# Pool-side gating of the indirect record scatters and block stores

A Trainium2 kernel in raw Bass, reviewed for correctness before it was run.

## The reference

~~~python
import numpy as np
import jax
import jax.numpy as jnp
def _softmax(x, axis=-1):
    return jax.nn.softmax(x, axis=axis)
def _gelu(x):
    return jax.nn.gelu(x, approximate=True)
def _silu(x):
    return jax.nn.silu(x)
def _sigmoid(x):
    return jax.nn.sigmoid(x)
def _layernorm(x, axis=-1, eps=1e-05):
    m = jnp.mean(x, axis=axis, keepdims=True)
    v = jnp.var(x, axis=axis, keepdims=True)
    return (x - m) / jnp.sqrt(v + eps)
def _scatter_add(tgt, idx, src, axis=0):
    return tgt.at[idx].add(src)
def _segment_sum(src, seg, n):
    return jax.ops.segment_sum(src, seg, n)
kernel_name = 'mk_audio_tower_d1_tok_audfeat1024_r4_dab1db'
def setup_inputs(seed: int=0):
    np.random.seed(seed)
    _w = jnp.asarray
    def _rec_inputs():
        import jax
        import jax.numpy as jnp
        _rk = jax.random.key(seed)
        x = -0.000125008 + 0.999885 * jax.random.normal(jax.random.fold_in(_rk, 1), (16, 128, 750), jnp.float32)
        return x
    x = _rec_inputs()
    def _L0_tok_setup():
        import jax, jax.numpy as jnp
        import numpy as np
        from jax import lax
        ALPHA = 0.1
        B, C_IN, T, D_MODEL = (32, 128, 512, 256)
        def _ewma_scan(xt):
            def step(carry, xi):
                carry = ALPHA * xi + (1.0 - ALPHA) * carry
                return (carry, carry)
            _, ys = lax.scan(step, xt[0], xt[1:])
            return jnp.concatenate([xt[:1], ys], axis=0)
        key = jax.random.key(seed)
        k_x, k_w, k_b = jax.random.split(key, 3)
        x = jax.random.normal(k_x, (B, C_IN, T), dtype=jnp.float32)
        bound = 1.0 / np.sqrt(C_IN)
        W = jax.random.uniform(k_w, (D_MODEL, C_IN), dtype=jnp.float32, minval=-bound, maxval=bound)
        b = jax.random.uniform(k_b, (D_MODEL,), dtype=jnp.float32, minval=-bound, maxval=bound)
        return {'x': x, 'W': W, 'b': b}
    _L0_tok_all = _L0_tok_setup()
    _L0_tok_in = {k: v for k, v in _L0_tok_all.items() if k in ('W', 'b')}
    del _L0_tok_all
    def _L0_attn_setup():
        import jax, jax.numpy as jnp
        import numpy as np
        DEPTH = 2
        DIM = 256
        SDIM = 64
        B = 64
        S = 64
        EPS = 1e-05
        def _run_selective_scan(x, Wd, bd, Wi, bi, A_log, Wo, bo):
            delta = jax.nn.softplus(jnp.einsum('bsd,dn->bsn', x, Wd) + bd)
            u = jnp.einsum('bsd,dn->bsn', x, Wi) + bi
            decay = jnp.exp(-delta * jax.nn.softplus(A_log))
            drive = delta * u
            def step(h, t):
                d, g = t
                h = d * h + g
                return (h, h)
            h0 = jnp.zeros((x.shape[0], Wd.shape[1]), x.dtype)
            final, hs = jax.lax.scan(step, h0, (decay.swapaxes(0, 1), drive.swapaxes(0, 1)))
            hs = hs.swapaxes(0, 1)
            y = jnp.einsum('bsn,nd->bsd', hs, Wo) + bo
            return (y, final)
        def _reference_tuple_inner(shot_embeddings, Wd, bd, Wi, bi, A_log, Wo, bo, Ws, bs, gamma, beta):
            hidden = shot_embeddings
            class_state = None
            for l in range(Wd.shape[0]):
                hidden, state = _run_selective_scan(hidden, Wd[l], bd[l], Wi[l], bi[l], A_log[l], Wo[l], bo[l])
                class_state = jnp.einsum('bn,nd->bd', state, Ws[l]) + bs[l]
                hidden = hidden + class_state[:, None, :]
            pooled = class_state + hidden.mean(axis=1)
            mu = pooled.mean(axis=-1, keepdims=True)
            var = pooled.var(axis=-1, keepdims=True)
            class_repr = (pooled - mu) / jnp.sqrt(var + EPS) * gamma + beta
            return (class_repr, hidden)
        key = jax.random.key(seed)
        ks = jax.random.split(key, 10)
        sc = 0.02
        return {'shot_embeddings': jax.random.normal(ks[0], (B, S, DIM), jnp.float32), 'Wd': jax.random.normal(ks[1], (DEPTH, DIM, SDIM), jnp.float32) * sc, 'bd': jnp.zeros((DEPTH, SDIM), jnp.float32), 'Wi': jax.random.normal(ks[2], (DEPTH, DIM, SDIM), jnp.float32) * sc, 'bi': jnp.zeros((DEPTH, SDIM), jnp.float32), 'A_log': jax.random.normal(ks[3], (DEPTH, SDIM), jnp.float32), 'Wo': jax.random.normal(ks[4], (DEPTH, SDIM, DIM), jnp.float32) * sc, 'bo': jnp.zeros((DEPTH, DIM), jnp.float32), 'Ws': jax.random.normal(ks[5], (DEPTH, SDIM, DIM), jnp.float32) * sc, 'bs': jnp.zeros((DEPTH, DIM), jnp.float32), 'gamma': jnp.ones((DIM,), jnp.float32), 'beta': jnp.zeros((DIM,), jnp.float32)}
    _L0_attn_all = _L0_attn_setup()
    _L0_attn_in = {k: v for k, v in _L0_attn_all.items() if k in ('Wd', 'bd', 'Wi', 'bi', 'A_log', 'Wo', 'bo', 'Ws', 'bs', 'gamma', 'beta')}
    del _L0_attn_all
    def _L0_ffn_setup():
        import jax, jax.numpy as jnp
        import numpy as np
        E = 16
        G = 4
        EPG = E // G
        K = 4
        TOPK_GROUP = 2
        PER_GROUP_K = K // TOPK_GROUP
        def _route(xf, router_w, correction_bias):
            S = xf.shape[0]
            logits = xf @ router_w.T
            scores = jax.nn.sigmoid(logits)
            sb = scores + correction_bias
            grp_top = jax.lax.top_k(sb.reshape(S, G, EPG), PER_GROUP_K)[0]
            group_scores = grp_top.sum(axis=-1)
            _, group_idx = jax.lax.top_k(group_scores, TOPK_GROUP)
            group_mask = jnp.zeros((S, G), sb.dtype).at[jnp.arange(S)[:, None], group_idx].set(1.0)
            score_mask = jnp.broadcast_to(group_mask[:, :, None], (S, G, EPG)).reshape(S, E)
            masked = jnp.where(score_mask > 0, sb, -jnp.inf)
            _, topk_idx = jax.lax.top_k(masked, K)
            w = jnp.take_along_axis(scores, topk_idx, axis=1)
            w = w / (w.sum(axis=-1, keepdims=True) + 1e-20)
            return (topk_idx, w, scores)
        key = jax.random.key(seed)
        ks = jax.random.split(key, 9)
        B, T, C, H, HS = (2, 256, 256, 64, 512)
        std = 0.02
        return {'x': jax.random.normal(ks[0], (B, T, C), jnp.float32), 'router_w': jax.random.normal(ks[1], (E, C), jnp.float32) * std, 'correction_bias': jnp.zeros((E,), jnp.float32), 'gate_w': jax.random.normal(ks[2], (E, C, H), jnp.float32) * std, 'up_w': jax.random.normal(ks[3], (E, C, H), jnp.float32) * std, 'down_w': jax.random.normal(ks[4], (E, H, C), jnp.float32) * std, 'shared_gate_w': jax.random.normal(ks[5], (HS, C), jnp.float32) * std, 'shared_up_w': jax.random.normal(ks[6], (HS, C), jnp.float32) * std, 'shared_down_w': jax.random.normal(ks[7], (C, HS), jnp.float32) * std}
    _L0_ffn_all = _L0_ffn_setup()
    _L0_ffn_in = {k: v for k, v in _L0_ffn_all.items() if k in ('router_w', 'correction_bias', 'gate_w', 'up_w', 'down_w', 'shared_gate_w', 'shared_up_w', 'shared_down_w')}
    del _L0_ffn_all
    return {'x': x, 'L0_tok_W': _L0_tok_in['W'], 'L0_tok_b': _L0_tok_in['b'], 'L0_attn_Wd': _L0_attn_in['Wd'], 'L0_attn_bd': _L0_attn_in['bd'], 'L0_attn_Wi': _L0_attn_in['Wi'], 'L0_attn_bi': _L0_attn_in['bi'], 'L0_attn_A_log': _L0_attn_in['A_log'], 'L0_attn_Wo': _L0_attn_in['Wo'], 'L0_attn_bo': _L0_attn_in['bo'], 'L0_attn_Ws': _L0_attn_in['Ws'], 'L0_attn_bs': _L0_attn_in['bs'], 'L0_attn_gamma': _L0_attn_in['gamma'], 'L0_attn_beta': _L0_attn_in['beta'], 'L0_ffn_router_w': _L0_ffn_in['router_w'], 'L0_ffn_correction_bias': _L0_ffn_in['correction_bias'], 'L0_ffn_gate_w': _L0_ffn_in['gate_w'], 'L0_ffn_up_w': _L0_ffn_in['up_w'], 'L0_ffn_down_w': _L0_ffn_in['down_w'], 'L0_ffn_shared_gate_w': _L0_ffn_in['shared_gate_w'], 'L0_ffn_shared_up_w': _L0_ffn_in['shared_up_w'], 'L0_ffn_shared_down_w': _L0_ffn_in['shared_down_w']}
def reference(x, L0_tok_W, L0_tok_b, L0_attn_Wd, L0_attn_bd, L0_attn_Wi, L0_attn_bi, L0_attn_A_log, L0_attn_Wo, L0_attn_bo, L0_attn_Ws, L0_attn_bs, L0_attn_gamma, L0_attn_beta, L0_ffn_router_w, L0_ffn_correction_bias, L0_ffn_gate_w, L0_ffn_up_w, L0_ffn_down_w, L0_ffn_shared_gate_w, L0_ffn_shared_up_w, L0_ffn_shared_down_w):
    import jax
    import jax.numpy as jnp
    def _L0_tok_ref(x, W, b):
        import jax, jax.numpy as jnp
        import numpy as np
        from jax import lax
        ALPHA = 0.1
        B, C_IN, T, D_MODEL = (32, 128, 512, 256)
        def _ewma_scan(xt):
            def step(carry, xi):
                carry = ALPHA * xi + (1.0 - ALPHA) * carry
                return (carry, carry)
            _, ys = lax.scan(step, xt[0], xt[1:])
            return jnp.concatenate([xt[:1], ys], axis=0)
        xp = jnp.transpose(x, (0, 2, 1))
        xt = jnp.moveaxis(xp, 1, 0)
        fwd = _ewma_scan(xt)
        bwd = _ewma_scan(xt[::-1])[::-1]
        ewma = jnp.moveaxis((fwd + bwd) * 0.5, 0, 1)
        return jnp.einsum('btc,dc->btd', ewma, W) + b
    def _L0_attn_ref(shot_embeddings, Wd, bd, Wi, bi, A_log, Wo, bo, Ws, bs, gamma, beta):
        import jax, jax.numpy as jnp
        import numpy as np
        DEPTH = 2
        DIM = 256
        SDIM = 64
        B = 64
        S = 64
        EPS = 1e-05
        def _run_selective_scan(x, Wd, bd, Wi, bi, A_log, Wo, bo):
            delta = jax.nn.softplus(jnp.einsum('bsd,dn->bsn', x, Wd) + bd)
            u = jnp.einsum('bsd,dn->bsn', x, Wi) + bi
            decay = jnp.exp(-delta * jax.nn.softplus(A_log))
            drive = delta * u
            def step(h, t):
                d, g = t
                h = d * h + g
                return (h, h)
            h0 = jnp.zeros((x.shape[0], Wd.shape[1]), x.dtype)
            final, hs = jax.lax.scan(step, h0, (decay.swapaxes(0, 1), drive.swapaxes(0, 1)))
            hs = hs.swapaxes(0, 1)
            y = jnp.einsum('bsn,nd->bsd', hs, Wo) + bo
            return (y, final)
        def _reference_tuple_inner(shot_embeddings, Wd, bd, Wi, bi, A_log, Wo, bo, Ws, bs, gamma, beta):
            hidden = shot_embeddings
            class_state = None
            for l in range(Wd.shape[0]):
                hidden, state = _run_selective_scan(hidden, Wd[l], bd[l], Wi[l], bi[l], A_log[l], Wo[l], bo[l])
                class_state = jnp.einsum('bn,nd->bd', state, Ws[l]) + bs[l]
                hidden = hidden + class_state[:, None, :]
            pooled = class_state + hidden.mean(axis=1)
            mu = pooled.mean(axis=-1, keepdims=True)
            var = pooled.var(axis=-1, keepdims=True)
            class_repr = (pooled - mu) / jnp.sqrt(var + EPS) * gamma + beta
            return (class_repr, hidden)
        return _reference_tuple_inner(shot_embeddings, Wd, bd, Wi, bi, A_log, Wo, bo, Ws, bs, gamma, beta)[1]
    def _L0_ffn_ref(x, router_w, correction_bias, gate_w, up_w, down_w, shared_gate_w, shared_up_w, shared_down_w):
        import jax, jax.numpy as jnp
        import numpy as np
        E = 16
        G = 4
        EPG = E // G
        K = 4
        TOPK_GROUP = 2
        PER_GROUP_K = K // TOPK_GROUP
        def _route(xf, router_w, correction_bias):
            S = xf.shape[0]
            logits = xf @ router_w.T
            scores = jax.nn.sigmoid(logits)
            sb = scores + correction_bias
            grp_top = jax.lax.top_k(sb.reshape(S, G, EPG), PER_GROUP_K)[0]
            group_scores = grp_top.sum(axis=-1)
            _, group_idx = jax.lax.top_k(group_scores, TOPK_GROUP)
            group_mask = jnp.zeros((S, G), sb.dtype).at[jnp.arange(S)[:, None], group_idx].set(1.0)
            score_mask = jnp.broadcast_to(group_mask[:, :, None], (S, G, EPG)).reshape(S, E)
            masked = jnp.where(score_mask > 0, sb, -jnp.inf)
            _, topk_idx = jax.lax.top_k(masked, K)
            w = jnp.take_along_axis(scores, topk_idx, axis=1)
            w = w / (w.sum(axis=-1, keepdims=True) + 1e-20)
            return (topk_idx, w, scores)
        B, T, C = x.shape
        S = B * T
        xf = x.reshape(S, C)
        sg = xf @ shared_gate_w.T
        su = xf @ shared_up_w.T
        shared_out = jax.nn.silu(sg) * su @ shared_down_w.T
        topk_idx, w, _scores = _route(xf, router_w, correction_bias)
        combine = jnp.zeros((S, E), xf.dtype).at[jnp.arange(S)[:, None], topk_idx].add(w)
        g = jnp.einsum('sc,ech->esh', xf, gate_w)
        u = jnp.einsum('sc,ech->esh', xf, up_w)
        h = jax.nn.silu(g) * u
        hw = h * combine.T[:, :, None]
        routed = jnp.einsum('esh,ehc->sc', hw, down_w)
        return (shared_out + routed).reshape(B, T, C)
    h = _L0_tok_ref(x, L0_tok_W, L0_tok_b)
    h = h + _L0_attn_ref(_layernorm(h, axis=-1), L0_attn_Wd, L0_attn_bd, L0_attn_Wi, L0_attn_bi, L0_attn_A_log, L0_attn_Wo, L0_attn_bo, L0_attn_Ws, L0_attn_bs, L0_attn_gamma, L0_attn_beta)
    h = h + _L0_ffn_ref(_layernorm(h, axis=-1), L0_ffn_router_w, L0_ffn_correction_bias, L0_ffn_gate_w, L0_ffn_up_w, L0_ffn_down_w, L0_ffn_shared_gate_w, L0_ffn_shared_up_w, L0_ffn_shared_down_w)
    return h
_drawn_inputs = setup_inputs
def setup_inputs(seed=0):
    import zlib
    import numpy as np
    out = dict(_drawn_inputs(seed))
    spreads = {'L0_attn_bd': (0.0, 0.8),
     'L0_attn_bi': (0.0, 0.1),
     'L0_attn_bo': (0.0, 0.1),
     'L0_attn_bs': (0.0, 0.1),
     'L0_attn_gamma': (1.0, 0.2),
     'L0_attn_beta': (0.0, 0.1),
     'L0_ffn_correction_bias': (0.0, 0.376)}
    factors = {'L0_ffn_router_w': 3.581, 'L0_ffn_up_w': 2.707, 'L0_ffn_down_w': 2.709}
    for name, (base, spread) in spreads.items():
        noise = np.random.default_rng([zlib.crc32(name.encode()), seed]).standard_normal(out[name].shape)
        drawn = base * np.exp(spread * noise) if base else spread * noise
        out[name] = jnp.asarray(drawn.astype(out[name].dtype))
    for name, factor in factors.items():
        out[name] = (out[name] * factor).astype(out[name].dtype)
    return out
~~~

## The kernel before

This version passed the check below.

Parts that the change does not touch are left out, as marked.

~~~python
from contextlib import ExitStack
import concourse.bass as bass
from concourse import mybir
F32 = mybir.dt.float32
F32R = mybir.dt.float32r
I32 = mybir.dt.int32
U32 = mybir.dt.uint32
ALU = mybir.AluOpType
ACT = mybir.ActivationFunctionType
AX = mybir.AxisListType
CHAIN = {
    0.0: [(1, "ewma", 0), (0, "y", (1, 0))],
    0.5: [(0, "y", (1, 1))],
    1.0: [(0, "logit", 0)],
    2.0: [(0, "ln2_stats", 1)],
    2.5: [(1, "load", 1)],
    3.5: [(0, "ln2_norm", 1)],
    4.0: [(1, "ewma", 1), (1, "tok", 0), (1, "tok", 1)],
    4.5: [(1, "ln1_stats", 0)],
    5.0: [(0, "x2t", (1, 0)), (0, "x2t", (1, 1)), (1, "tok", 2)],
    5.5: [(0, "y", (2, 0)), (1, "spread", 0)],
    6.0: [(1, "tok", 3), (0, "logit", 1)],
# ... lines 23 to 59 left out
PREPARE = {
# ... lines 61 to 76 left out
CLASSES = ((0, 1), (0, 2), (0, 3), (1, 2), (1, 3), (2, 3))
def audio_tower_kernel(nc, x, tok_w, tok_b, wd, bd, wi, bi, a_log, wo, bo, ws, bs, router_w, corr_bias,
                       gate_w, up_w, down_w, sh_gate_w, sh_up_w, sh_down_w, out):
    B, C, T = x.shape
    D = tok_w.shape[0]
    N = wd.shape[2]
    E, _, H = gate_w.shape
    HS = sh_gate_w.shape[0]
    P = 128
    NP = B // 2
    TT = 500
    NT = 2 * T // TT
    TP = 125
    SUB = TT // TP
    NJ = NT * SUB
    KD = D // P
    M = HS // P
    MR = E * H // P
    NG, EG = 4, E // 4
    GH = EG * H
    SLOTS = NT * M
    PER = 3
    TICKS = SLOTS * PER
    ALPHA = 0.1
    EPS = 1e-5
    BIG = 3e38
    LAG = 2
    W_IN, W_FOLD = 6 + 1, 4 + 2 + 4 + 4 + 1
    NCLS = len(CLASSES)
    CAP = -(-B * T // P) * P
    NBLK = (B * T - NCLS) // P + NCLS
    SPARE = NBLK - -(-B * T // P)
    W8, ID, REC = 2 * D, 2 * D + 8, 2 * D + 16
    NONE = 1 << 20
    U = 6
    NL = NBLK // U
    assert C == P and D == 2 * P and 2 * N == P and 2 * H == P and 2 * T == NT * TT and M == 4 and GH == D
    assert 2 * T == NJ * TP and NBLK % U >= 3 and E == NG * EG and EG == 4
    with ExitStack() as ctx:
        def sb(name, shape, dt=F32):
            return ctx.enter_context(nc.sbuf_tensor(name, shape, dt))
        def ps(name, shape):
            return ctx.enter_context(nc.psum_tensor(name, shape, F32))
        def sem(name):
            return ctx.enter_context(nc.semaphore(name))
        gate_hi, gate_lo = (sb(f"gate_{s}", [P, KD, HS], F32R) for s in ("hi", "lo"))
        up_hi, up_lo = (sb(f"up_{s}", [P, KD, HS], F32R) for s in ("hi", "lo"))
        down_hi, down_lo = (sb(f"down_{s}", [P, M, D], F32R) for s in ("hi", "lo"))
        gu_hi, gu_lo = (sb(f"gu_{s}", [P, KD, NG, 2 * GH], F32R) for s in ("hi", "lo"))
        dr_hi, dr_lo = (sb(f"dr_{s}", [P, MR, D], F32R) for s in ("hi", "lo"))
        rec_t = sb("rec", [P, NJ * REC])
        rec = rec_t[0:TP, :].rearrange("p (j r) -> p j r", r=REC)
        h2 = rec[:, :, D:2 * D]
        h_tok_t = sb("h_tok", [P, NJ * D])
        h_tok = h_tok_t[0:TP, :].rearrange("p (j d) -> p j d", d=D)
        x_in = sb("x_in", [P, T])
        fw = sb("fw", [P, T])
        ew_hi = sb("ew_hi", [P, 2, T], F32R)
        ew_lo = sb("ew_lo", [P, 2, T], F32R)
        ends10 = sb("ends10", [P, 2, 2])
        x_hi = sb("x_hi", [P, NT, KD, TT], F32R)
        x_lo = sb("x_lo", [P, NT, KD, TT], F32R)
        zt = sb("zt", [P, T])
        ut = sb("ut", [P, T])
        t1 = sb("t1", [P, T])
        t2 = sb("t2", [P, T])
        rb01 = sb("rb01", [P, 2, TT])
        rb = [rb01[:, 0, :], rb01[:, 1, :], t2[:, 0:TT]]
        states = sb("states", [P, 2, T], F32R)
        blocks = sb("blocks", [P, 3, TT])
        blocks_flat = blocks[:, :, :].rearrange("p a n -> p (a n)")
        sg, hid = blocks[:, 0:2, :], blocks[:, 2, :]
        hid_hi = sb("hid_hi", [P, 3, TT], F32R)
        hid_lo = sb("hid_lo", [P, 3, TT], F32R)
        rstd_dram = nc.dram_tensor("rstd_scratch", (NT, TT), F32, kind="Internal").ap()
        records = nc.dram_tensor("records", (NCLS * CAP + SPARE * P, REC), F32, kind="Internal").ap()
        ident = sb("ident", [P, P])
        tw_hi = sb("tw_hi", [P, D], F32R)
        tw_lo = sb("tw_lo", [P, D], F32R)
        f_hi = sb("f_hi", [P, P], F32R)
        f_lo = sb("f_lo", [P, P], F32R)
        cb0 = sb("cb0", [P, 1])
        g_hi = sb("g_hi", [P, P], F32R)
        g_lo = sb("g_lo", [P, P], F32R)
        sbd = sb("sbd", [P, 2, P])
        wo_hi = sb("wo_hi", [P, D], F32R)
        wo_lo = sb("wo_lo", [P, D], F32R)
        ws1 = sb("ws1", [P, 2, D])
        tokb_bc = sb("tokb_bc", [TP, D])
        brow = sb("brow", [TP, D])
        rows = sb("rows", [TP, 2, D])
        LO = 2 * E
        rw = sb("rw", [P, KD, LO + E], F32R)
        corr_bc = sb("corr_bc", [TP, E])
        vecs = sb("vecs", [P, 6])
        nspa = sb("nspa", [P, 2])
        spt = sb("spt", [P, 4])
        bias1 = sb("bias1", [P, 2])
        bias1s = sb("bias1s", [P, 2])
        c09 = sb("c09", [P, 1])
        mhalf = sb("mhalf", [TP, SUB])
        stats = [sb(f"stats{n}", [TP, SUB, 6]) for n in (1, 2)]
        halves = [sb(f"halves{n}", [TP, SUB, 2]) for n in (1, 2)]
        mv = [sb(f"mv{n}", [TP, SUB, 2]) for n in (1, 2)]
        rstd = [sb(f"rstd{n}", [TP, SUB]) for n in (1, 2)]
        nmr = sb("nmr", [TP, SUB])
        sc = sb("sc", [TP, NJ * E])
        sbias = sb("sbias", [TP, NJ * E])
        ge1 = sb("ge1", [TP, NJ, NG])
        winit = sb("winit", [TP, NG])
        gmask = sb("gmask", [TP, NJ * NG])
        gpen = fw[0:TP, 0:NJ * NG]
        masked = sbias
        pairs6 = fw[0:TP, 0:NJ * NG * 6].rearrange("p (g n) -> p g n", n=6)
        gscore = fw[0:TP, 0:NJ * E]
        marked = fw[0:TP, NJ * NG * 6:NJ * NG * 6 + NJ * E]
        gs, wins = (fw[0:TP, 480 + n * NJ * NG:480 + (n + 1) * NJ * NG].rearrange("p (j g) -> p j g", g=NG)
                    for n in range(2))
        ge2 = fw[0:TP, 576:576 + NJ * 2].rearrange("p (j g) -> p j g", g=2)
        ge3 = fw[0:TP, 600:600 + NJ].rearrange("p (j g) -> p j g", g=1)
        top8 = fw[0:TP, 480:480 + NJ * 8].rearrange("p (j n) -> p j n", n=8)
        marks = fw[0:TP, 480 + NJ * 8:480 + 2 * NJ * 8].rearrange("p (j n) -> p j n", n=8)
        wsel = marked.rearrange("p (j e) -> p j e", e=E)
        picked = fw[0:TP, 0:NJ * E].rearrange("p (j e) -> p j e", e=E)
        wsum = sb("wsum", [TP, NJ])
        grp = [sb(f"grp{n}", [TP, NJ, NG]) for n in range(2)]
        onehot = fw[0:TP, 192:192 + NCLS * NJ].rearrange("p (c j) -> p c j", c=NCLS)
        place = fw[0:TP, 672:672 + NCLS * NJ].rearrange("p (c j) -> p c j", c=NCLS)
        one = sb("one", [P, 1])
        before_t = sb("before_t", [TP, TP])
        keep = sb("keep", [P, NCLS, NJ + 1])
        counts = sb("counts", [P, NCLS, NJ + 1])
        upto = sb("upto", [P, NCLS, NJ + 1])
        posf = sb("posf", [TP, NJ])
        pos = sb("pos", [TP, NJ], U32)
        ids = sb("ids", [TP, NJ])
        capc = sb("capc", [P, NCLS])
        tb = x_in[:, 400:400 + 8 * NCLS].rearrange("p (n c) -> p n c", c=NCLS)
        step_c = sb("step_c", [1, 2, NCLS])
        lane = sb("lane", [P, 1])
        padf = x_in[:, 456:456 + NCLS].bitcast(U32)
        none_rec = zt[:, 0:REC]
        past = ut[0:1, 0:NBLK * NCLS].rearrange("p (k c) -> p k c", c=NCLS)
        nth_blk = t1[0:1, 0:NBLK * NCLS].rearrange("p (k c) -> p k c", c=NCLS)
        terms = t2[0:1, 0:NBLK * NCLS].rearrange("p (k c) -> p k c", c=NCLS)
        tab_f = fw[0:1, 0:3 * NBLK].rearrange("p (n k) -> p n k", n=3)
        table = x_in[0:1, 0:4 * NBLK].bitcast(I32).rearrange("p (k n) -> p k n", n=4)
        wraw = zt[:, 0:2 * P].rearrange("p (k c) -> p k c", k=KD)
        ones = zt[:, 2 * P:3 * P]
        wdi0 = ut[:, 0:2 * P].rearrange("p (k n) -> p k n", k=KD)
        CH = E * H
        chunk = [rec_t[:, n * CH:(n + 1) * CH] for n in range(3)]
        sh_b = rec_t[:, 3 * CH:3 * CH + M * D]
        spare = rec_t[:, 3 * CH + M * D:]
        wosT = spare[:, 0:4 * P].rearrange("p (o k n) -> p o k n", o=2, k=KD)
        rraw = spare[0:E, 4 * P:4 * P + D]
        fold_raw = spare[:, 4 * P + D:4 * P + 5 * D]
        wdi1 = fold_raw[:, 0:D].rearrange("p (k n) -> p k n", k=KD)
        wo_raw = fold_raw[:, D:2 * D]
        wos = fold_raw[:, 2 * D:4 * D].rearrange("p (o d) -> p o d", o=2)
        tokb_col = sb("tokb_col", [P, KD])
        bcol = sb("bcol", [P, KD, 2])
        bsum = sb("bsum", [P, KD])
        routed_parts = []
        for at in (0, GH):
            for k in range(KD):
                routed_parts.append((gu_hi[:, k, :, at:at + GH], gu_lo[:, k, :, at:at + GH]))
        for m0 in (0, MR // 2):
            routed_parts.append((dr_hi[:, m0:m0 + MR // 2, :], dr_lo[:, m0:m0 + MR // 2, :]))
        sh_a = blocks_flat[:, 0:M * D]
        sh_raw = [sh_a, sh_b, sh_a]
        rec2 = [rec_t[:, s * REC:(s + 1) * REC] for s in range(U)]
        x_hi_flat = x_hi[:, :, :, :].rearrange("p t k n -> p (t k n)")
        x_lo_flat = x_lo[:, :, :, :].rearrange("p t k n -> p (t k n)")
        bx_hi = [x_hi_flat[:, s * D:(s + 1) * D].rearrange("p (k n) -> p k n", k=KD) for s in range(2)]
        bx_lo = [x_lo_flat[:, s * D:(s + 1) * D].rearrange("p (k n) -> p k n", k=KD) for s in range(2)]
        bsg = [blocks_flat[:, s * 2 * GH:(s + 1) * 2 * GH] for s in range(2)]
        bhid = [t1[:, 0:2 * GH], t2[:, 0:2 * GH]]
        hid_hi_flat = hid_hi[:, :, :].rearrange("p a n -> p (a n)")
        hid_lo_flat = hid_lo[:, :, :].rearrange("p a n -> p (a n)")
        bh_hi = [hid_hi_flat[:, s * 2 * GH:(s + 1) * 2 * GH].rearrange("p (m n) -> p m n", m=4) for s in range(2)]
        bh_lo = [hid_lo_flat[:, s * 2 * GH:(s + 1) * 2 * GH].rearrange("p (m n) -> p m n", m=4) for s in range(2)]
        gu_ps = ps("gu_ps", [P, 4, 512])
        g_ps, u_ps = gu_ps[:, 0:2, :], gu_ps[:, 2:4, :]
        ch_ps = ps("ch_ps", [P, 2, 512])
        d_ps = ps("d_ps", [P, SUB, D])
        fold_ps = [g_ps[:, 0, :], g_ps[:, 1, :], u_ps[:, 0, :], u_ps[:, 1, :],
                   d_ps[:, 0:2, :].rearrange("p j d -> p (j d)")]
        shared_ps = fold_ps + [d_ps[:, 2:4, :].rearrange("p j d -> p (j d)")]
        bh_ps = ch_ps[:, 0, :].rearrange("p (m n) -> p m n", m=4)
        bx_ps = ch_ps[:, 1, 0:D].rearrange("p (k n) -> p k n", k=KD)
        bd_ps = [d_ps[:, 2 * s, :] for s in range(2)]
        S = {name: sem(name) for name in (
            "x_in0", "x_in1", "zeroed", "zeroed_rw", "ones_done", "w_tok", "w_pre", "w_in", "w_fold", "w_routed0",
            "w_routed1", "w_routed2", "w_shared0", "w_shared1", "ident_done", "const_done", "fold_mm", "fold_ev",
            "wo_hi_done", "g_hi_done", "rw_hi_done", "spa", "spa_dve", "routed_hi", "routed_lo", "shared_mm",
            "shared_hi", "shared_lo", "ends_done", "scan_done", "ew_done", "ew_hi_done", "ew_lo_done", "tw_hi_done",
            "f_hi_done", "tok_mm", "tok_ev", "st1", "aggr1", "rstd1", "rstd_st", "rb0", "rb1", "rb2", "pre_mm",
            "z_ev", "u_ev", "abs_done", "relu_done", "exp_done", "ln_done", "delta_done", "decay_done",
            "drive_done", "ssm_done", "st_hi", "st_lo", "carry_mm", "carry_ev", "row_mm", "row_ev", "res_done",
            "y_mm", "y_ev", "st2", "aggr2", "rstd2", "nmr", "xn2", "x2t_mm", "xhi_done", "xlo_done", "logit_mm",
            "logit_sum", "score_exp", "route", "place_mm", "place_ev", "place_sum", "placed", "weighed",
            "recorded", "table", "tabled", "none_st", "pad_st",
            "sorted0", "sorted1", "sorted2", "gate_mm", "up_mm", "down_mm", "silu_done", "hid_done", "hi_done",
            "lo_done", "fin_done", "pool_const", "bx_mm", "bx_hi", "bx_lo", "bgu_mm", "bsilu", "bweighted", "bhid",
            "bh_mm", "bh_hi", "bh_lo", "bd_mm", "bfin", *(f"block_in{s}" for s in range(U)),
            *(f"block_out{s}" for s in range(U)))}
        def nth(pair, per_pair, n):
            return pair * per_pair + n
        def wait(eng, name, value):
            if not (isinstance(value, int) and value <= 0):
                eng.wait_ge(S[name], value)
        def inc(ins, name):
            return ins.then_inc(S[name], 1)
        ZU = [1, 3, 4]
        ROUTE = {"scores": 0, "groups": 10, "pick": 18, "weights": 26}
        NROUTE = 30
        NAGGR = 7
        def reads_of(step, arg, pair):
            if step == "tok":
                return [("tok_ev", nth(pair, 6, arg + 1))]
            if step == "pre":
                v = nth(pair, 8, 4 * arg[0] + ZU[arg[1]])
                return [("z_ev", v), ("u_ev", v)]
            if step == "carry":
                return [("carry_ev", nth(pair, 1, 1))]
            if step == "class_row":
                return [("row_ev", nth(pair, 1, 1))]
            if step == "y":
                return [("y_ev", nth(pair, 6, 2 * arg[0] + arg[1] + 1))]
            if step == "x2t":
                return [("xlo_done", nth(pair, 6, 2 * arg[0] + arg[1] + 1))]
            if step == "logit":
                return [("logit_sum", nth(pair, 3, arg + 1))]
            if step == "place":
                return [("place_ev", nth(pair, 1, 1))]
            return None
        PE_STEPS = ("tok", "pre", "carry", "class_row", "y", "x2t", "logit", "place")
        in_order = [(which, step, arg) for at in sorted(CHAIN) for which, step, arg in CHAIN[at] if step in PE_STEPS]
        bank_of = {(step, arg): n % 2 for n, (_, step, arg) in enumerate(in_order)}
        last_in = [None, None]
# ... lines 318 to 365 left out
        def _(sp):
# ... lines 367 to 402 left out
                        routed_chunk(n)
                elif what == "routed" and 1 <= n <= 3:
                    routed_chunk(n - 1 + 3)
                elif what == "shared" and n == KD:
                    sp.wait_ge(S["shared_mm"], KD)
                    sp.dma_start(sh_raw[2].rearrange("p (k n) -> p k n", k=KD),
                                 sh_down_w.rearrange("(k p) n -> p k n", p=P)).then_inc(S["w_shared0"], 16)
            def load_x(pair, b):
                wait(sp, "ew_done", nth(pair, 2, b))
                sp.dma_start(x_in[:], x_v[pair][:, b, :]).then_inc(S[f"x_in{b}"], 16)
            def spread(s, pair):
                wait(sp, "rstd1", nth(pair, NT, s + 1))
                sp.dma_start(rstd_dram[s].rearrange("(j p) -> p j", p=TP), rstd[0][:],
                             allow_slow_non_contiguous=True).then_inc(S["rstd_st"], 16)
                wait(sp, "rstd_st", nth(pair, 16 * NT, 16 * (s + 1)))
                sp.dma_start(rb[s], rstd_dram[s].partition_broadcast(P)).then_inc(S[f"rb{s}"], 16)
            def chain(step, arg, pair):
                if step == "spread":
                    spread(arg, pair)
                elif step == "load" and not is_first(pair):
                    load_x(pair, arg)
            def iteration(pair, have_next):
                if have_next:
                    load_x(pair + 1, 0)
                for tick in range(TICKS):
                    for half in (0.0, 0.5):
                        for step, arg, of in chain_at(tick + half, pair, have_next):
                            chain(step, arg, of)
            def load_block(i, u, first):
                if not first:
                    wait(sp, f"block_out{u}", nth(i, 16, 0))
                at = sp.value_load(table[0:1, bass.ds(nth(i, U, u), 1), 0:1], min_val=0,
                                   max_val=NCLS * CAP + (SPARE - 1) * P)
                sp.dma_start(rec2[u], records[bass.ds(at, P), :]).then_inc(S[f"block_in{u}"], 16)
            for at in sorted({*CHAIN, *PREPARE}):
                for what, n in PREPARE.get(at, ()):
                    prepare(what, n)
                for step, arg, of in chain_at(at, -1, True, have_this=False):
                    chain(step, arg, of)
            iteration(0, True)
            with sp.Fori(1, NP - 1) as i:
                iteration(i, True)
            iteration(NP - 1, False)
            sp.wait_ge(S["tabled"], 2)
            for s in range(SPARE):
                sp.dma_start(records[NCLS * CAP + s * P:NCLS * CAP + (s + 1) * P, :],
                             none_rec).then_inc(S["none_st"], 16)
            for t in range(NT):
                sp.wait_ge(S[f"sorted{t}"], 16 * SUB * NP)
            sp.wait_ge(S["none_st"], 16 * SPARE)
            sp.wait_ge(S["pad_st"], 16 * NCLS)
            sp.wait_ge(S["tabled"], 3)
            block_loop(sp, load_block)
            for s in range(U):
                sp.wait_ge(S[f"block_out{s}"], 16 * len(range(s, NBLK, U)))
        @block.gpsimd
        def _(pool):
            pool.memset(ident[:], 0.0).then_inc(S["ident_done"], 1)
            pool.wait_ge(S["ident_done"], 1)
            pool.affine_select(out=ident[:], in_=ident[:], compare_op=ALU.not_equal, fill=1.0, base=0,
                               pattern=[[-1, P]], channel_multiplier=1).then_inc(S["ident_done"], 1)
            def prepare(what, n):
                if what == "routed":
                    hi_p, lo_p = routed_parts[n]
                    pool.wait_ge(S["routed_hi"], n + 1)
                    inc(pool.tensor_tensor(lo_p, chunk[n % 3].rearrange("p (g n) -> p g n", g=4), hi_p.bitcast(F32),
                                           ALU.subtract), "routed_lo")
            def constants():
                inc(pool.memset(before_t[:], 0.0), "pool_const")
                pool.wait_ge(S["pool_const"], 1)
                inc(pool.affine_select(out=before_t[:], in_=before_t[:], compare_op=ALU.is_ge, fill=1.0, base=0,
                                       pattern=[[-1, TP]], channel_multiplier=1), "pool_const")
                inc(pool.iota(ids[:], pattern=[[TP, NJ]], base=0, channel_multiplier=1,
                              allow_small_or_imprecise_dtypes=True), "pool_const")
                inc(pool.iota(lane[:], pattern=[[0, 1]], base=0, channel_multiplier=1,
                              allow_small_or_imprecise_dtypes=True), "pool_const")
            def chain(step, arg, pair):
                if step == "ewma":
                    x_b, fw_b = scans_of(pair, arg)
                    if not is_first(pair):
                        wait(pool, "scan_done", nth(pair, 4, 2 * arg + 2))
                        inc(pool.tensor_tensor(fw_b, fw_b, x_b, ALU.add), "ew_done")
                    wait(pool, "ew_hi_done", nth(pair, 2, arg + 1))
                    inc(pool.tensor_tensor(ew_lo[:, arg, :], fw_b, ew_hi[:, arg, :].bitcast(F32), ALU.subtract),
                        "ew_lo_done")
                elif step in ("ln1_stats", "ln2_stats"):
                    n = int(step[2]) - 1
                    wait(pool, f"aggr{n + 1}", nth(pair, NT * NAGGR, NAGGR * (arg + 1)))
                    if n == 0:
                        wait(pool, "rstd_st", nth(pair, 16 * NT, 16 * arg))
                    else:
                        wait(pool, "xn2", nth(pair, 3, arg))
                    inc(pool.tensor_tensor(rstd[n][:], mv[n][:, :, 1], mhalf[:], ALU.pow), f"rstd{n + 1}")
                elif step == "residual":
                    wait(pool, "row_ev", nth(pair, 1, 1))
                    hv = h_tok[:, 2 * arg:2 * arg + 2, :]
                    row = rows[:, arg // 3, :].unsqueeze(1).broadcast_to([TP, 2, D])
                    inc(pool.tensor_tensor(hv, hv, row, ALU.add), "res_done")
                elif step == "scatter":
                    scatter(pair, arg)
            def scatter(pair, t):
                pool.wait_ge(S["pool_const"], 4)
                wait(pool, "recorded", nth(pair, 1, 1))
                wait(pool, "fin_done", nth(pair, 2 * NT, 2 * t + 2))
                for j in range(t * SUB, (t + 1) * SUB):
                    pool.indirect_dma_start(out=records, out_offset=bass.IndirectOffsetOnAxis(pos[:, j:j + 1], 0),
                                            in_=rec[:, j, :], in_offset=None).then_inc(S[f"sorted{t}"], 16)
            def ffn(pair, idx):
                wait(pool, "hi_done", nth(pair, SLOTS, idx + 1))
                wait(pool, "down_mm", nth(pair, SLOTS, idx - 2))
                inc(pool.tensor_tensor(hid_lo[:, idx % 3, :], hid,
                                       hid_hi[:, idx % 3, :].bitcast(F32), ALU.subtract), "lo_done")
            def iteration(pair, have_next, first=False):
                if not have_next:
                    pool.iota(nth_blk, pattern=[[1, NBLK], [0, NCLS]], base=0, channel_multiplier=0,
                              allow_small_or_imprecise_dtypes=True).then_inc(S["pool_const"], 1)
                for tick in range(TICKS):
                    if tick == 4 and not first:
                        scatter(pair - 1, NT - 1)
                    if tick == 30 and not have_next:
                        fill_up()
                    for step, arg, of in chain_at(tick + 0.0, pair, have_next):
                        chain(step, arg, of)
                    for step, arg, of in chain_at(tick + 0.5, pair, have_next):
                        chain(step, arg, of)
                    if tick % PER == 0:
                        ffn(pair, tick // PER)
            def fill_up():
                pool.wait_ge(S["tabled"], 2)
                for c in range(NCLS):
                    pool.indirect_dma_start(out=records, out_offset=bass.IndirectOffsetOnAxis(padf[:, c:c + 1], 0),
                                            in_=none_rec, in_offset=None, bounds_check=NCLS * CAP - 1,
                                            oob_is_err=False).then_inc(S["pad_st"], 16)
            def store_block(i, u, first):
                pool.wait_ge(S["tabled"], 3)
                wait(pool, "bfin", nth(i, U, u + 1))
                pool.indirect_dma_start(out=out_rows,
                                        out_offset=bass.IndirectOffsetOnAxis(rec2[u][:, ID:ID + 1].bitcast(U32), 0),
                                        in_=rec2[u][:, D:2 * D], in_offset=None, bounds_check=B * T - 1,
                                        oob_is_err=False).then_inc(S[f"block_out{u}"], 16)
            inc(pool.memset(rw[:].bitcast(F32), 0.0), "zeroed_rw")
            constants()
            pool.wait_ge(S["const_done"], 2)
            for at in sorted({*CHAIN, *PREPARE}):
                for what, n in PREPARE.get(at, ()):
                    prepare(what, n)
                for step, arg, of in chain_at(at, -1, True, have_this=False):
                    chain(step, arg, of)
            iteration(0, True, first=True)
            with pool.Fori(1, NP - 1) as i:
                iteration(i, True)
            iteration(NP - 1, False)
            scatter(NP - 1, NT - 1)
            block_loop(pool, store_block)
        @block.scalar
        def _(act):
            act.dma_start(tokb_bc[:], tok_b.partition_broadcast(TP)).then_inc(S["w_tok"], 16)
            act.dma_start(tokb_col[:, :].unsqueeze(2), tok_b.rearrange("(k p a) -> p k a", p=P, a=1),
                          allow_slow_non_contiguous=True).then_inc(S["w_pre"], 16)
            def prepare(what, n):
                if what == "small_loads":
                    for half in (vecs[0:N, :], vecs[N:P, :]):
                        for n, a in enumerate((bd, bi, a_log)):
                            act.dma_start(half[:, 2 * n:2 * n + 2], a.rearrange("l n -> n l"),
                                          allow_slow_non_contiguous=True).then_inc(S["w_in"], 16)
                    act.dma_start(corr_bc[:], corr_bias.partition_broadcast(TP)).then_inc(S["w_in"], 16)
                    for n, (a, dst) in enumerate(((bo, brow[:]), (bs, rows[:, 0, :]))):
                        act.dma_start(bcol[:, :, n:n + 1], a[0].rearrange("(k p a) -> p k a", p=P, a=1),
                                      allow_slow_non_contiguous=True).then_inc(S["w_fold"], 16)
                        act.dma_start(dst, a[1].partition_broadcast(TP)).then_inc(S["w_fold"], 16)
                    act.dma_start(rraw, router_w[:, :]).then_inc(S["w_fold"], 16)
                elif what == "softplus":
                    act.wait_ge(S["w_in"], 16 * W_IN)
                    inc(act.activation(spt[:, 0:2], vecs[:, 4:6], ACT.Abs), "spa")
                    act.wait_ge(S["spa"], 1)
                    inc(act.activation(spt[:, 2:4], spt[:, 0:2], ACT.Exp, scale=-1.0), "spa")
                    act.wait_ge(S["spa"], 2)
                    inc(act.activation(spt[:, 0:2], spt[:, 2:4], ACT.Ln, bias=1.0), "spa")
                elif what == "routed":
                    act.wait_ge(S[f"w_routed{n % 3}"], 16 * (n // 3 + 1))
                    inc(act.activation(routed_parts[n][0], chunk[n % 3].rearrange("p (g n) -> p g n", g=4), ACT.Copy),
                        "routed_hi")
            def chain(step, arg, pair):
                if step == "ewma":
                    wait(act, "ew_done", nth(pair, 2, arg + 1))
                    wait(act, "tok_mm", nth(pair - 1, 6, 3 * (arg + 1)))
                    wait(act, "pre_mm", nth(pair - 1, 6, 3))
                    inc(act.activation(ew_hi[:, arg, :], scans_of(pair, arg)[1], ACT.Copy), "ew_hi_done")
                elif step == "pre" and arg[0] == 1:
                    s = arg[1]
                    wait(act, "pre_mm", nth(pair, 6, 3 + s + 1))
                    wait(act, "ssm_done", nth(pair, 2, 1))
                    for b, c0, n, at in pieces(s):
                        inc(act.activation(zt[b * N:(b + 1) * N, c0:c0 + n], ch(step, arg, pair)[0:N, at:at + n],
                                           ACT.Copy), "z_ev")
                elif step == "split":
                    layer, b = arg
                    own = slice(b * N, (b + 1) * N)
                    wait(act, "ssm_done", nth(pair, 2, layer + 1))
                    if layer == 0:
                        wait(act, "y_mm", nth(pair - 1, 6, 6))
                    else:
                        wait(act, "pre_mm", nth(pair, 6, 6))
                    inc(act.activation(states[own, b, :], t1[own, :], ACT.Copy), "st_hi")
                elif step == "ssm_log":
                    bz = vecs[:, 0:1] if arg == 0 else bias1s[:, 0:1]
                    wait(act, "z_ev", nth(pair, 8, 4 * arg + 4))
                    if arg == 0:
                        wait(act, "row_mm", nth(pair - 1, 1, 1))
                        wait(act, "st_lo", nth(pair - 1, 4, 4))
                    else:
                        wait(act, "st_lo", nth(pair, 4, 2))
                        wait(act, "carry_ev", nth(pair, 1, 1))
                    inc(act.activation(t1[:], zt[:], ACT.Abs, bias=bz), "abs_done")
                    wait(act, "abs_done", nth(pair, 2, arg + 1))
                    inc(act.activation(t1[:], t1[:], ACT.Exp, scale=-1.0), "exp_done")
                    wait(act, "exp_done", nth(pair, 2, arg + 1))
                    inc(act.activation(t1[:], t1[:], ACT.Ln, bias=1.0), "ln_done")
                elif step == "ssm_decay":
                    wait(act, "delta_done", nth(pair, 2, arg + 1))
                    inc(act.activation(zt[:], t2[:], ACT.Exp, scale=nspa[:, arg:arg + 1]), "decay_done")
                elif step == "ln2_norm":
                    wait(act, "nmr", nth(pair, 3, arg + 1))
                    for j in range(SUB):
                        last = act.activation(rec[:, arg * SUB + j, 0:D], h2[:, arg * SUB + j, :], ACT.Identity,
                                              bias=nmr[:, j:j + 1], scale=rstd[1][:, j:j + 1])
                    inc(last, "xn2")
                elif step == "x2t":
                    t, k = arg
                    wait(act, "x2t_mm", nth(pair, 6, 2 * t + k + 1))
                    if k == 0:
                        wait(act, "up_mm", nth(pair - 1, SLOTS, M * (t + 1)))
                        wait(act, "logit_mm", nth(pair - 1, 3, t + 1))
                    inc(act.activation(x_hi[:, t, k, :], ch(step, arg, pair)[:, 0:TT], ACT.Copy), "xhi_done")
                elif step == "score_exp":
                    wait(act, "logit_sum", nth(pair, 3, 3))
                    inc(act.activation(sc[:], sc[:], ACT.Exp, scale=-1.0), "score_exp")
            def ffn(pair, idx):
                wait(act, "gate_mm", nth(pair, SLOTS, idx + 1))
                wait(act, "hid_done", nth(pair, SLOTS, idx - 1))
                inc(act.activation(sg[:, idx % 2, :], g_ps[:, idx % 2, 0:TT], ACT.Silu), "silu_done")
            def ffn_hi(pair, idx):
# ... lines 645 to 688 left out
        def _(dve):
# ... lines 690 to 1029 left out
            def table_of_blocks():
                inc(dve.memset(none_rec, 0.0), "table")
                dve.wait_ge(S["table"], 1)
                inc(dve.memset(none_rec[:, ID:ID + 1].bitcast(I32), NONE), "tabled")
                end, size, whole, last, odd, at, filled, where = (tb[:, n, :] for n in range(8))
                def then(ins, n):
# ... lines 1036 to 1043 left out
                then(dve.tensor_scalar(filled, whole, float(P), None, ALU.mult), 8)
                dve.wait_ge(S["pool_const"], 5)
                then(dve.tensor_scalar(at, size, lane[:, 0:1], None, ALU.add), 9)
                then(dve.tensor_tensor(odd, at, filled, ALU.is_ge), 10)
                then(dve.tensor_scalar(where, end, lane[:, 0:1], None, ALU.add), 11)
                inc(dve.scalar_tensor_tensor(padf, odd, float(NONE), where, ALU.mult, ALU.add), "tabled")
                then(dve.tensor_tensor_scan(last, one[:, 0:1].broadcast_to([P, NCLS]), whole, 0.0, ALU.mult, ALU.add), 12)
                then(dve.tensor_tensor(past, nth_blk, last[0:1, :].unsqueeze(1).broadcast_to([1, NBLK, NCLS]),
# ... lines 1052 to 1060 left out
                for n in range(3):
                    done = dve.tensor_copy(table[:, :, n], tab_f[:, n, :])
                inc(done, "tabled")
            def ffn(pair, idx):
                wait(dve, "silu_done", nth(pair, SLOTS, idx + 1))
# ... lines 1066 to 1131 left out
        def _(pe):
            pe.wait_ge(S["ident_done"], 2)
            pe.wait_ge(S["pool_const"], 2)
            def prepare(what, n):
                if what == "tokw":
# ... lines 1137 to 1368 left out
            for n in range(LAG):
                down(NP - 1, SLOTS + n - LAG)
            pe.wait_ge(S["tabled"], 3)
            block_x(0, 0, 0)
            block_loop(pe, ffn_block)
# ... lines 1374 to 1376 left out
_INS = ["x", "L0_tok_W", "L0_tok_b", "L0_attn_Wd", "L0_attn_bd", "L0_attn_Wi", "L0_attn_bi", "L0_attn_A_log",
# ... lines 1378 to 1380 left out
def kernel(**inputs):
# ... lines 1382 to 1387 left out
    for name in _INS:
        a = _np.ascontiguousarray(inputs[name])
        arrays[f"in_{name}_dram"] = a
        args.append(nc.dram_tensor(f"in_{name}_dram", a.shape, _mybir.dt.from_np(a.dtype), kind="ExternalInput").ap())
    shape = (inputs["x"].shape[0], inputs["x"].shape[2], inputs["L0_tok_W"].shape[0])
    args.append(nc.dram_tensor("out_0_dram", shape, _mybir.dt.float32, kind="ExternalOutput").ap())
# ... lines 1394 to 1397 left out
~~~

## The change

The Pool queue issues the indirect DMAs that scatter token records by expert-pair class and later store the finished blocks. Two waits on long-settled semaphores, `pool_const` and `tabled`, are dropped from these paths. In their place `gone_on()` puts a one-element Pool add after the real waits and before the first DMA, so that an engine instruction passes the waits ahead of the descriptors. A two-float scratch `gate_t`, zeroed once at the start, serves as its operands.

~~~diff
--- before.py
+++ after.py
@@ -213,8 +213,9 @@
         capc = sb("capc", [P, NCLS])
         tb = x_in[:, 400:400 + 8 * NCLS].rearrange("p (n c) -> p n c", c=NCLS)
         step_c = sb("step_c", [1, 2, NCLS])
         lane = sb("lane", [P, 1])
+        gate_t = sb("gate_t", [1, 2])
         padf = x_in[:, 456:456 + NCLS].bitcast(U32)
         none_rec = zt[:, 0:REC]
         past = ut[0:1, 0:NBLK * NCLS].rearrange("p (k c) -> p k c", c=NCLS)
         nth_blk = t1[0:1, 0:NBLK * NCLS].rearrange("p (k c) -> p k c", c=NCLS)
@@ -499,12 +500,14 @@
                     row = rows[:, arg // 3, :].unsqueeze(1).broadcast_to([TP, 2, D])
                     inc(pool.tensor_tensor(hv, hv, row, ALU.add), "res_done")
                 elif step == "scatter":
                     scatter(pair, arg)
+            def gone_on():
+                pool.tensor_tensor(gate_t[:, 0:1], gate_t[:, 1:2], gate_t[:, 1:2], ALU.add)
             def scatter(pair, t):
-                pool.wait_ge(S["pool_const"], 4)
                 wait(pool, "recorded", nth(pair, 1, 1))
                 wait(pool, "fin_done", nth(pair, 2 * NT, 2 * t + 2))
+                gone_on()
                 for j in range(t * SUB, (t + 1) * SUB):
                     pool.indirect_dma_start(out=records, out_offset=bass.IndirectOffsetOnAxis(pos[:, j:j + 1], 0),
                                             in_=rec[:, j, :], in_offset=None).then_inc(S[f"sorted{t}"], 16)
             def ffn(pair, idx):
@@ -533,15 +536,16 @@
                     pool.indirect_dma_start(out=records, out_offset=bass.IndirectOffsetOnAxis(padf[:, c:c + 1], 0),
                                             in_=none_rec, in_offset=None, bounds_check=NCLS * CAP - 1,
                                             oob_is_err=False).then_inc(S["pad_st"], 16)
             def store_block(i, u, first):
-                pool.wait_ge(S["tabled"], 3)
                 wait(pool, "bfin", nth(i, U, u + 1))
+                gone_on()
                 pool.indirect_dma_start(out=out_rows,
                                         out_offset=bass.IndirectOffsetOnAxis(rec2[u][:, ID:ID + 1].bitcast(U32), 0),
                                         in_=rec2[u][:, D:2 * D], in_offset=None, bounds_check=B * T - 1,
                                         oob_is_err=False).then_inc(S[f"block_out{u}"], 16)
             inc(pool.memset(rw[:].bitcast(F32), 0.0), "zeroed_rw")
+            pool.memset(gate_t[:], 0.0)
             constants()
             pool.wait_ge(S["const_done"], 2)
             for at in sorted({*CHAIN, *PREPARE}):
                 for what, n in PREPARE.get(at, ()):
~~~

## The check

The check is the build for the chip, then a run in the instruction-level simulator with its race detector on. The run must end, and the outputs must be finite and agree with the reference within bounds. The ways it can end:

A. it passes
B. a data race: two accesses to the same memory (SBUF, PSUM or DRAM) that nothing orders, a PSUM bank conflict among them
C. a semaphore race: a wait that different increments can meet, or an increment or clear that is not ordered with a wait and can change what the wait sees
D. deadlock or hang: instructions wait on each other for ever, whether the build finds the cycle, the simulator stops, or the run times out
E. NaN or inf turns up in an output or on the way
F. wrong values: finite, but they differ from the reference by more than the check allows
G. a read of memory that was never written or still holds another tile's data, or an access out of bounds
H. the build refuses the kernel: no space, an operand or instruction that the hardware rules do not allow, or a check of the builder such as low-precision accumulation
I. the chip stops the program with an error

## The review, before the run

**Dropped wait in `scatter`.** `pool_const` counts `before_t` twice, then `ids`, then `lane`, reaching 4. A fifth increment comes from the `nth_blk` iota in the last iteration. `scatter` reads `pos` and `rec`, and both are covered by the kept waits on `recorded` and `fin_done`. Pool itself reads neither `ids` nor `lane` here. DVE's `dve.wait_ge(S["pool_const"], 5)` is unchanged, and no ordering that `scatter` needs is lost.

**Dropped wait in `store_block`.** The store reads `rec2[u]`, both its ID column and columns D to 2D. SP loads that slot only after `sp.wait_ge(S["tabled"], 3)`, and PE enters its block loop after the same value. Pool's `wait(pool, "bfin", nth(i, U, u + 1))` follows DVE's finish of that block, so `tabled` ≥ 3 already holds transitively. `fill_up` keeps its own wait for `tabled` ≥ 2 before using `padf` and `none_rec`.

**Semaphore counts.** `gone_on` increments nothing. `sorted{t}` still totals 16·SUB·NP = 16·4·8 = 512, and `block_out{u}` still gets 16 per store. Removing waits cannot create a cycle, and the new op waits for nothing beyond what the DMA already waited for. Each path keeps its real waits ahead of both `gone_on` and the DMA on one Pool stream.

**`gate_t`, first use.** `pool.memset(gate_t[:], 0.0)` writes both floats, so the read of column 1 is initialised and the sum is 0. The memset has no increment of its own. The next Pool memset, of `before_t`, increments `pool_const`, and Pool then waits for 1. Completion of that later instruction covers the earlier one if completion is in order. ACT's `ln2_norm` already relies on this by incrementing only after its last activation.

**`gate_t`, repeated use.** This place deserves the least trust. Every `gone_on` writes `gate_t[:, 0:1]`, and none signals completion.
- Between scatters, Pool's `ffn` gives a chain: `lo_done` to PE or DVE, then a later Pool wait.
- Between consecutive stores there is no such chain. `bfin` for the next block does not depend on Pool's previous add, and `block_out{u}` returns only through slot reuse six blocks later.

What remains is a write after write on one engine. Input column 1 is never rewritten, so there is no read after write from one call to the next.

The tensor sits on partition 0, so one Q7 core performs every access. The Trainium skill's GPSIMD Engine Reference puts the hazard between consecutive Pool instructions in reading partitions that a different core wrote. All the writes also store the same zero. On that basis the pair is ordered in practice.

A detector that demands a semaphore for any same-engine overlap would still object. The author did place a wait between the two overlapping `none_rec` memsets on DVE, which keeps this risk high.

**Space.** Summing the visible SBUF tensors gives about 212,164 bytes per partition. With each tensor rounded up to 32 bytes the sum is about 212,800. The Trainium skill's SBUF page gives roughly 208 KiB usable, which is 212,992 bytes. `gate_t` adds 8 bytes, or 32 if rounded, so it fits. The margin is thin if the builder keeps constants of its own in SBUF.

**Operand rules.** `tensor_tensor` on `[1,1]` fp32 SBUF operands starts on partition 0, is 4-byte aligned, and uses the same argument order as the kernel's other Pool calls. No PSUM is touched.

**Numerics.** No value that reaches the output changes.

Chances: A 51%, B 35%, C 1%, D 2%, E 0.5%, F 2%, G 1%, H 7%, I 0.5%.

Forecast: A

## The result

The version failed with a data race.

~~~text
RaceCondition: Single-core race (core 0)
WRITE(gate_t) without proper synchronization with prior op WRITE(gate_t) which is Pool instruction #364, but this WRITE is only synchronized with Pool instructions through #363.
Prior Instruction I-933 :  PL TensorTensor wait:S[fin_done]>=48 out=[dt.float32@gate_t_set:[[2, 1], [1, 1]]] in=[dt.float32@gate_t_set+1:[[2, 1], [1, 1]], dt.float32@gate_t_set+1:[[2, 1], [1, 1]]] op=AluOpType.add 
Current Instruction I-947 :  PL TensorTensor wait:S[bfin]>=1 out=[dt.float32@gate_t_set:[[2, 1], [1, 1]]] in=[dt.float32@gate_t_set+1:[[2, 1], [1, 1]], dt.float32@gate_t_set+1:[[2, 1], [1, 1]]] op=AluOpType.add 
~~~

## The repair

A later version passed the same check. Against the failing version:

~~~diff
--- before.py
+++ after.py
@@ -530,40 +530,41 @@
                         chain(step, arg, of)
                     if tick % PER == 0:
                         ffn(pair, tick // PER)
             def fill_up():
                 pool.wait_ge(S["tabled"], 2)
                 for c in range(NCLS):
                     pool.indirect_dma_start(out=records, out_offset=bass.IndirectOffsetOnAxis(padf[:, c:c + 1], 0),
                                             in_=none_rec, in_offset=None, bounds_check=NCLS * CAP - 1,
                                             oob_is_err=False).then_inc(S["pad_st"], 16)
-            def store_block(i, u, first):
-                wait(pool, "bfin", nth(i, U, u + 1))
-                gone_on()
+            def store_block(n):
+                u = n % U
+                pool.wait_ge(S["bfin"], n + 1)
                 pool.indirect_dma_start(out=out_rows,
                                         out_offset=bass.IndirectOffsetOnAxis(rec2[u][:, ID:ID + 1].bitcast(U32), 0),
                                         in_=rec2[u][:, D:2 * D], in_offset=None, bounds_check=B * T - 1,
                                         oob_is_err=False).then_inc(S[f"block_out{u}"], 16)
             inc(pool.memset(rw[:].bitcast(F32), 0.0), "zeroed_rw")
             pool.memset(gate_t[:], 0.0)
             constants()
             pool.wait_ge(S["const_done"], 2)
             for at in sorted({*CHAIN, *PREPARE}):
                 for what, n in PREPARE.get(at, ()):
                     prepare(what, n)
                 for step, arg, of in chain_at(at, -1, True, have_this=False):
                     chain(step, arg, of)
             iteration(0, True, first=True)
             with pool.Fori(1, NP - 1) as i:
                 iteration(i, True)
             iteration(NP - 1, False)
             scatter(NP - 1, NT - 1)
-            block_loop(pool, store_block)
+            for n in range(NBLK):
+                store_block(n)
         @block.scalar
         def _(act):
             act.dma_start(tokb_bc[:], tok_b.partition_broadcast(TP)).then_inc(S["w_tok"], 16)
             act.dma_start(tokb_col[:, :].unsqueeze(2), tok_b.rearrange("(k p a) -> p k a", p=P, a=1),
                           allow_slow_non_contiguous=True).then_inc(S["w_pre"], 16)
             def prepare(what, n):
                 if what == "small_loads":
                     for half in (vecs[0:N, :], vecs[N:P, :]):
                         for n, a in enumerate((bd, bi, a_log)):
~~~

## Why

The fault is that `gone_on()` writes `gate_t[:, 0:1]` on every call, and carries no increment that a wait could name. The two calls in the message follow from the waits printed there.

**The prior write.** It waits for `S[fin_done]>=48`. In `scatter` the wait is `wait(pool, "fin_done", nth(pair, 2 * NT, 2 * t + 2))`. With T = 750 and TT = 500, NT is 3, and with B = 16, NP is 8. Only pair 7, t = 2 gives 7·6 + 6 = 48. That is `scatter(NP - 1, NT - 1)`, the last scatter, called after `iteration(NP - 1, False)`.

**The current write.** It waits for `S[bfin]>=1`. `nth(i, U, u + 1)` is 1 only for i = 0, u = 0, so this is the first `store_block`, and its `gone_on()` is the next write of the same word.

**What lies between them.** In Pool's code as printed (the body of `block_loop` is left out), only `scatter`'s four indirect DMAs and the wait for `bfin` stand between the two adds. The DMAs increment `sorted2`; SP waits for the `sorted` semaphores before it loads blocks, and the block path ends in `bfin`. That chain proves that the DMAs landed. The message shows that the checker does not take it as proof that the add in front of them completed: the add is Pool instruction #364, and the second write is "only synchronized with Pool instructions through #363". The order is one instruction short.

The earlier scatters were not reported. Each is followed by Pool `ffn` subtractions that increment `lo_done`, and the next scatter's `fin_done` can rest on those. This fits the same counting, if a signalled later Pool instruction covers the unsignalled ones before it. After the last scatter no such instruction follows. #363 may be the subtraction of the last slot, but the numbering is not shown, so that stays open.

**The repair.** The deciding line is the removal of `gone_on()` from `store_block`. With it gone, the last scatter's add is the last write of `gate_t`, and no store touches the tensor. This removes the accused pair, and likewise any pair between one store and the next, for which no covering signal is visible. It adds no synchronisation; the unordered access is deleted, and the store path gives up the extra instruction. Nothing reads column 0, so no result depends on it.

The other lines do not bear on this race. Replacing `block_loop(pool, store_block)` with `for n in range(NBLK)` unrolls 99 stores. `S["bfin"], n + 1` is the same value as before with n = i·U + u, now an immediate on every trip. The data address and `block_out{u}` are unchanged. Unrolling alone would leave the same two writes adjacent (not run).

The dropped waits on `pool_const` and `tabled` stay dropped in the passing version, so they were not the cause. `gone_on()` stays in `scatter`, and that passes.

**Not settled.** The run stopped at this pair, so whether consecutive stores would also have been reported is not shown. Nor is there a run with only the `gone_on()` line removed, or with an increment and a wait added to the add.

## On a chip

No harm is likely on a chip: every `gone_on()` writes the same 0 + 0 into a word that nothing reads, so either order leaves the same bytes. The Trainium skill's GPSIMD Engine Reference also assigns partition 0 to a single Q7 core and describes stale reads only for data that a different core wrote. This rests on the code and that page; no chip run is shown.

## The review in hindsight

The review named the right buffer and hazard, a write after write on `gate_t` with no completion signal, but forecast A. What went wrong is the weight given to "On that basis the pair is ordered in practice." It let one core's behaviour and the equal values outweigh the review's own warning about a question that the race detector settles by semaphores. Neither is something the detector was shown to consider.

Its list of pairs was also incomplete. It took scatter to scatter and store to store, and skipped the change from the last scatter to the first store, which is the pair reported. The code shows `scatter(NP - 1, NT - 1)` directly before `block_loop(pool, store_block)`, with no Pool `ffn` between them to lend a signal.

The kernel's habit on Pool itself pointed the same way. `ident` and `before_t` are each written by a memset and then rewritten by `affine_select`, with a wait on Pool's own semaphore between. The review cited only the DVE example, `none_rec`, and then gave it too little weight.

The rest held: the dropped waits, the space and the operand rules are all borne out by the passing version, which keeps `gate_t` and leaves those waits out.

## What to carry to other kernels

A helper instruction with a scratch output is still a write: when it is called repeatedly on Pool, VectorE or ScalarE, each call needs an order to the one before, even on the same engine and with equal values. List consecutive calls in program order across phase changes, and for each pair find an explicit drain of that engine between them, or a signalled compute instruction of the same engine, not a nop, at or after the first call that the second call's wait depends on. The completion of a DMA issued after a compute instruction did not count here as completion of that instruction.
